# Graph network: edge-list adjacency build, then GCN, SAGE, GRU and decoder

A Trainium2 kernel in raw Bass, and a series of changes to it. Each change is traced through the code, then its result is given.

The first block builds one dense table in HBM, `W_adj` with edge weights, and starts another, `C_adj` with edge counts, whose adds Pool finishes in the second block. The sync engine zeroes them by DMA while 49 batches of 2048 edges pass through the vector engine, which compares keys, and the tensor engine, which sums duplicates in PSUM; Pool then adds one column of 128 cells per indirect DMA, duplicates being sent to a spare region. Semaphores order the steps: `w_zeroed` and `c_zeroed` for the zeroing, `cell_set` for each batch's indices, and `w_added` and `c_added` between groups of adds. The second block runs the layer stages, streaming table rows through a nine-slot ring into matmuls over 49 chunks of 128 nodes, with DVE, ScalarE and Pool finishing units of four chunks. Node features are kept in `x_nm`, `h_nm` and `h_fm`, with chunks padded from 49 to 52.

## The inputs

The reference program's inputs, by name, type and shape:

~~~text
x: float32 [6250, 128]
src: int32 [100000]
dst: int32 [100000]
edge_attr_8: float32 [100000, 8]
edge_weight: float32 [100000]
L0_gnn_W1: float32 [128, 128]
L0_gnn_b1: float32 [128]
L0_gnn_W2: float32 [128, 128]
L0_gnn_b2: float32 [128]
L0_gnn_W3: float32 [128, 128]
L0_gnn_b3: float32 [128]
L0_gnn_Wl: float32 [128, 128]
L0_gnn_bl: float32 [128]
L1_gnn_W1_self: float32 [128, 128]
L1_gnn_W1_neigh: float32 [128, 128]
L1_gnn_b1: float32 [128]
L1_gnn_W2_self: float32 [128, 128]
L1_gnn_W2_neigh: float32 [128, 128]
L1_gnn_b2: float32 [128]
L2_gnn_enc_w1: float32 [128, 128]
L2_gnn_enc_b1: float32 [128]
L2_gnn_enc_w2: float32 [128, 128]
L2_gnn_enc_b2: float32 [128]
L2_gnn_conv_w: float32 [5, 128, 128]
L2_gnn_gru_wih: float32 [384, 128]
L2_gnn_gru_whh: float32 [384, 128]
L2_gnn_gru_bih: float32 [384]
L2_gnn_gru_bhh: float32 [384]
L2_gnn_dec_w1: float32 [128, 128]
L2_gnn_dec_b1: float32 [128]
L2_gnn_dec_w2: float32 [128, 128]
L2_gnn_dec_b2: float32 [128]
L3_gnn_W: float32 [128, 128]
L3_gnn_b: float32 [128]
~~~

## The kernel

This version passes the check below. Parts that the changes do not touch are left out, as marked.

~~~python
from contextlib import ExitStack, contextmanager
import concourse.bass as bass
from concourse import mybir
F32, BF16, F16 = mybir.dt.float32, mybir.dt.bfloat16, mybir.dt.float16
I32, U16 = mybir.dt.int32, mybir.dt.uint16
ALU, ACT, AX = mybir.AluOpType, mybir.ActivationFunctionType, mybir.AxisListType.X
ds = bass.ds
P = 128
D = 128
N = 6250
E = 100000
CHUNKS = -(-N // P)
NP = CHUNKS * P
TAIL = N - (CHUNKS - 1) * P
STEPS = 5
EPS = 1e-5
ARENA = 49000
TB = 16
B = P * TB
NB = -(-E // B)
TILES = NB * TB
EDGES = TILES * P
EQ_PAIR = (TB + 1) * P
EQ_FAR = TB * P
EQ_SLOT = EQ_FAR * (TB // 2 + 1)
DUMP = NP * NP
SPARE = P * TB
ZONES = 13
FILL_FROM = 18
HALF_UP = (CHUNKS + 1) // 2
C_RUN, C_CUTS = 1024, 12
C_RUNS = NP * CHUNKS // C_RUN // C_CUTS * C_CUTS
KEY_BIT = 0x20000000
BANK = 512
UC = 4
UNITS = -(-CHUNKS // UC)
PAD = UNITS * UC
BLOCKS = UNITS
SWEEPS = ((0, 4, 0), (4, 3, 4), (7, 3, 0), (10, 3, 4))
SLOT = 4 * BANK
LAP = 8
LAPS = (CHUNKS - 1) // LAP
USED0 = LAP
LN_SCALE = 1024.0
WEIGHTS = ("W1", "W2", "W3T", "Wl", "W1s", "W1n", "W2s", "W2n", "E1T", "E2T", "D1T", "D2T", "L3W",
           "wihT0", "wihT1", "wihT2", "whhT0", "whhT1", "whhT2", "cT0", "cT1", "cT2", "cT3", "cT4")
ROWS = ("b1", "b2", "bl", "sb1", "sb2", "db2", "b4")
COLS = ("b3", "eb1", "eb2", "bi0", "bi1", "bi2", "bh0", "bh1", "bh2", "db1")
def block_width(b):
    return min(BANK, NP - b * BANK)
def walk(eng, lead, main, after):
    lead(0, 0)
    main(0, 0)
    with eng.Fori(0, (UNITS - 1) // 2) as i:
        for q in (1, 0):
            j = 2 * i + (2 - q)
            lead(j, q)
            after(2 * i + (1 - q), 1 - q)
            main(j, q)
    after(UNITS - 1, 0)
def nothing(j, q):
    pass
class Count:
    def __init__(self, eng, sem):
        self.eng, self.sem, self.n, self.over = eng, sem, 0, None
    def mark(self, ins):
        ins.then_inc(self.sem, 1)
        self.n += 1
    def value(self, back=0):
        n = self.n - back
        return n if self.over is None else self.over[0] * self.over[1] + n
    def wait(self, back=0):
        self.eng.wait_ge(self.sem, self.value(back))
    @contextmanager
    def loop(self, start, end, per):
        base = self.n
        with self.eng.Fori(start, end) as i:
            self.over, self.n = (i, per), base - start * per
            yield i
            assert self.n == base - start * per + per, (self.n, base, per)
        self.over, self.n = None, base + (end - start) * per
def carve(arena):
    at = [0]
    def take(parts, shape, dtype):
        size = 1
        for s in shape:
            size *= s
        words = -(-size * (2 if dtype in (BF16, F16, U16) else 4) // 32) * 8
        ap = arena[0:parts, at[0]:at[0] + words]
        at[0] += words
        assert at[0] <= arena.shape[1], at[0]
        if dtype != F32:
            ap = ap.bitcast(dtype)
        ap = ap[:, 0:size]
        if len(shape) > 1:
            names = "abcd"[:len(shape)]
            ap = ap.rearrange(f"p ({' '.join(names)}) -> p {' '.join(names)}",
                              **{n: s for n, s in zip(names, shape)})
        return ap
    return take, at
def build_adjacency(nc, io, sems, persist, take, at, psum, c_added):
    W_adj, C_adj, keys = (io[k] for k in ("W_adj", "C_adj", "keys"))
    idx, cnt, deg, ident, zero = (persist[k] for k in ("idx", "cnt", "deg", "ident", "zero"))
    psS = psum[:, 0:2, :]
    psD = psum[:, 3, :]
    psZ = psum[0:ZONES, 4, 0:P]
    Eq = take(P, [2, EQ_SLOT], BF16)
    end = at[0]
# ... lines 109 to 111 left out
    cell, tmp = (take(P, [TILES], I32) for _ in range(2))
    row_ends = take(P, [2, TILES], I32)
    row_key, row_tmp = take(P, [TILES], I32), take(P, [TILES], I32)
    dst_f = take(P, [TILES], F32)
    at[0] = end
    key, flip, spare = (take(P, [TILES], I32) for _ in range(3))
    spare0 = take(P, [TB], I32)
    dlo, dhi = take(P, [TILES], BF16), take(P, [TILES], BF16)
    V = take(P, [TILES, 4], BF16)
    ones = take(P, [16], BF16)
    ramp, rampb = take(P, [P], F32), take(P, [P], BF16)
    pcol = take(P, [1], F32)
    upto = take(P, [P], BF16)
    krow = take(P, [2, B], F32)
    Et = take(P, [2, TB, P], BF16)
    ohl, ohh, ohv = take(P, [2, TB, P], BF16), take(P, [2, TB, CHUNKS], BF16), take(P, [2, TB, 4, CHUNKS], BF16)
    total, more = take(P, [2, TB], F32), take(P, [TB], F32)
    mask = take(P, [TB], I32)
    far, pool_tick = take(P, [ZONES], F32), take(P, [ZONES + 2], F32)
    farthest, zones = take(ZONES, [1], F32), take(ZONES, [1], I32)
    wsum = take(P, [TILES], F32)
    names = "rows_in edges_in ramps ident_set zero_set key_set keys_out far_set far_turned zones_set row_used " \
            "equal_set own_set batch_counted cell_set w_added dve_step merged hot_set dump_zeroed x_pad_set"
    s = {n: sems(n) for n in names.split()}
    row_in = [sems(f"row_in{i}") for i in range(2)]
    w_zeroed = [sems(f"w_zeroed{i}") for i in range(2)]
    c_zeroed = [sems(f"c_zeroed{i}") for i in range(2)]
    loaded = persist["loaded"]
    def row_start(j):
        return j * EQ_PAIR if j < TB // 2 else (TB - 1 - j) * EQ_PAIR + (j + 1) * P
    def block_of(j, i):
        at = row_start(j) + (i - j) * P
        return slice(at, at + P)
    def own_at(i):
        return i if i < TB // 2 else TB // 2 + TB - 1 - i
    block = nc.Block()
    with block:
        @block.sync
        def _(sp):
            sp.wait_ge(s["zero_set"], 1)
            sp.wait_ge(s["keys_out"], 16)
            W_rows = W_adj[0:DUMP, :].rearrange("(c p k) o -> p c (k o)", p=P, k=NP)
            halves = ((0, HALF_UP), (HALF_UP, CHUNKS))
            sp.dma_start(W_adj[DUMP:DUMP + SPARE, :].rearrange("(p c) o -> p (c o)", c=16),
                         zero[:, 0:16]).then_inc(s["dump_zeroed"], 16)
            for z in range(BLOCKS):
                at_, width = z * BANK, block_width(z)
                for u, (c0, c1) in enumerate(halves):
                    if z:
                        sp.wait_ge(w_zeroed[u], 16 * z)
                    sp.dma_start(W_rows[:, c0:c1, at_:at_ + width],
                                 zero[:, 0:width].unsqueeze(1).to_broadcast([P, c1 - c0, width])) \
                        .then_inc(w_zeroed[u], 16)
            z16 = zero.bitcast(F16)
            C_flat = C_adj[0:DUMP, :].rearrange("(p k) o -> p (k o)", p=P)
            C_parts = C_flat[:, 0:C_RUNS * C_RUN].rearrange("p (a b k) -> p a b k", a=C_CUTS, k=C_RUN)
            for a in range(C_CUTS):
                if a >= 2:
                    sp.wait_ge(c_zeroed[a % 2], 16 * (a // 2))
                sp.dma_start(C_parts[:, a], z16.unsqueeze(1).to_broadcast([P, C_RUNS // C_CUTS, C_RUN])) \
                    .then_inc(c_zeroed[a % 2], 16)
            for u in range(2):
                sp.wait_ge(w_zeroed[u], 16 * BLOCKS)
                sp.wait_ge(c_zeroed[u], 16 * (C_CUTS // 2))
            sp.dma_start(C_flat[:, C_RUNS * C_RUN:], z16[:, 0:NP * CHUNKS - C_RUNS * C_RUN]) \
                .then_inc(s["dump_zeroed"], 16)
            sp.dma_start(C_adj[DUMP:DUMP + SPARE, :].rearrange("(p c) o -> p (c o)", c=16),
                         z16[:, 0:16]).then_inc(s["dump_zeroed"], 16)
            sp.wait_ge(s["dump_zeroed"], 48)
            sp.wait_ge(s["batch_counted"], 1)
            x, x_nm = io["x"], persist["x_nm"]
            sp.dma_start(x_nm[:, 0:CHUNKS - 1, :],
                         x[0:(CHUNKS - 1) * P, :].rearrange("(c p) f -> p c f", p=P)).then_inc(loaded, 16)
            sp.wait_ge(s["x_pad_set"], 1)
            sp.dma_start(x_nm[0:TAIL, CHUNKS - 1, :], x[(CHUNKS - 1) * P:, :]).then_inc(loaded, 16)
            sp.dma_start(persist["weights"], io["weights"].rearrange("w p f -> p w f")).then_inc(loaded, 16)
            sp.dma_start(persist["rows"], io["rows"].rearrange("r f -> (r f)").unsqueeze(0)
                         .to_broadcast([P, len(ROWS) * D]).rearrange("p (r f) -> p r f", f=D)).then_inc(loaded, 16)
            sp.dma_start(persist["cols"], io["cols"]).then_inc(loaded, 16)
        @block.scalar
        def _(act):
            for to, of in ((row_ends[:, 0, :], io["src"]), (row_ends[:, 1, :], io["dst"])):
                act.dma_start(to, of.rearrange("(p t) -> p t", t=TILES)).then_inc(s["rows_in"], 16)
            for to, of in ((ends[:, 1, :], io["dst_t"]), (ends[:, 0, :], io["src_t"]), (w, io["ew_t"])):
                act.dma_start(to, of).then_inc(s["edges_in"], 16)
            act.wait_ge(s["key_set"], 1)
            act.dma_start(keys.rearrange("(p t) -> p t", t=TILES), row_key).then_inc(s["keys_out"], 16)
            act.wait_ge(s["keys_out"], 16)
            rows = keys.rearrange("(b e) -> b e", e=B)
            for b in range(NB):
                if b >= 2:
                    act.wait_ge(s["row_used"], b - 1)
                act.dma_start(krow[:, b % 2, :].bitcast(I32),
                              rows[b:b + 1, :].to_broadcast([P, B])).then_inc(row_in[b % 2], 16)
        @block.gpsimd
        def _(pool):
            for to, step in ((ramp, 0), (pcol, 1)):
                pool.iota(to, [[1, to.shape[1]]], base=0, channel_multiplier=step,
                          allow_small_or_imprecise_dtypes=True).then_inc(s["ramps"], 1)
            pool.iota(spare0, [[1, TB]], base=0, channel_multiplier=TB).then_inc(s["ramps"], 1)
            pool.iota(rest, [[P, TILES]], base=0, channel_multiplier=1,
                      allow_small_or_imprecise_dtypes=True).then_inc(s["ramps"], 1)
            pool.memset(pool_tick, 0.0).then_inc(s["ramps"], 1)
            pool.wait_ge(s["ramps"], 5)
            pool.memset(ident, 1.0).then_inc(s["ident_set"], 1)
            pool.wait_ge(s["ident_set"], 1)
            pool.affine_select(out=ident, in_=ident, compare_op=ALU.is_equal, fill=0.0, base=0,
                               pattern=[[-1, P]], channel_multiplier=1).then_inc(s["ident_set"], 1)
            pool.wait_ge(s["dump_zeroed"], 16)
            pool.wait_ge(s["zones_set"], 1)
            for b in range(NB):
                if b <= ZONES:
                    zeroed = 16 * BLOCKS if b == ZONES else \
                        pool.value_load(zones[b:b + 1, 0:1], min_val=16, max_val=16 * BLOCKS)
                    for u in range(2):
                        pool.wait_ge(w_zeroed[u], zeroed)
                    pool.tensor_tensor(pool_tick[:, b + 1:b + 2], pool_tick[:, 0:1], pool_tick[:, 0:1], ALU.add)
                pool.wait_ge(s["cell_set"], b + 1)
                if b:
                    pool.wait_ge(s["w_added"], 16 * TB * b)
                for j in range(TB):
                    add_column(pool, W_adj, idx, wsum, b * TB + j).then_inc(s["w_added"], 16)
                if b >= FILL_FROM:
                    c = b - FILL_FROM
                    if c == 0:
                        for u in range(2):
                            pool.wait_ge(c_zeroed[u], 16 * (C_CUTS // 2))
                        pool.wait_ge(s["dump_zeroed"], 48)
                    if c and c % TB == 0:
                        pool.wait_ge(c_added, 16 * c)
                    add_column(pool, C_adj, idx, cnt, c).then_inc(c_added, 16)
            pool.wait_ge(s["w_added"], 16 * TILES)
        @block.vector
        def _(dve):
            step = Count(dve, s["dve_step"])
            def link(ins):
                step.mark(ins)
                step.wait()
            dve.memset(zero, 0.0).then_inc(s["zero_set"], 1)
            dve.memset(persist["x_nm"][:, CHUNKS - 1:, :].rearrange("p a b -> p (a b)"), 0.0).then_inc(s["x_pad_set"], 1)
            def cells(to, of_src, of_dst, high, keep_high=None, keep_low=None):
                link(dve.tensor_scalar(to, of_src, float(CHUNKS), None, ALU.mult))
                link(dve.tensor_scalar(high, of_dst, 7, None, ALU.logical_shift_right))
                if keep_high is not None:
                    dve.tensor_copy(keep_high, high)
                link(dve.tensor_tensor(to, to, high, ALU.add))
                link(dve.tensor_scalar(to, to, 7, None, ALU.logical_shift_left))
                link(dve.tensor_scalar(high, of_dst, P - 1, None, ALU.bitwise_and))
                if keep_low is not None:
                    dve.tensor_copy(keep_low, high)
                link(dve.tensor_tensor(to, to, high, ALU.bitwise_or))
            dve.wait_ge(s["rows_in"], 32)
            cells(row_key, row_ends[:, 0, :], row_ends[:, 1, :], row_tmp)
            dve.tensor_scalar(row_key, row_key, KEY_BIT, None, ALU.bitwise_or).then_inc(s["key_set"], 1)
            dve.wait_ge(s["edges_in"], 48)
            link(dve.tensor_copy(dst_f[:, 0:ZONES * TB], ends[:, 1, 0:ZONES * TB]))
            dve.tensor_reduce(far, dst_f[:, 0:ZONES * TB].rearrange("p (b j) -> p b j", j=TB), AX, ALU.max) \
                .then_inc(s["far_set"], 1)
            cells(cell, ends[:, 0, :], ends[:, 1, :], tmp, dhi, dlo)
            dve.tensor_scalar(key, cell, KEY_BIT, None, ALU.bitwise_or)
            dve.wait_ge(s["far_turned"], 1)
            link(dve.tensor_reduce(farthest, psZ, AX, ALU.max))
            link(dve.tensor_copy(zones, farthest))
            link(dve.tensor_scalar(zones, zones, 9, None, ALU.logical_shift_right))
            dve.tensor_scalar(zones, zones, 16.0, 16.0, ALU.mult, ALU.add).then_inc(s["zones_set"], 1)
            dve.wait_ge(s["ramps"], 5)
            dve.tensor_scalar(V[:, :, 3], rest, E - 0.5, None, ALU.is_lt)
            link(dve.tensor_scalar(spare0, spare0, DUMP, None, ALU.bitwise_or))
            link(dve.tensor_copy(spare.bitcast(U16).rearrange("p (b j) -> p b j", j=2 * TB),
                                 spare0.bitcast(U16).unsqueeze(1).to_broadcast([P, NB, 2 * TB])))
            dve.tensor_tensor(flip, cell, spare, ALU.bitwise_xor)
            link(dve.tensor_copy(V[:, :, 0], w))
            link(dve.tensor_tensor(rest, w, V[:, :, 0], ALU.subtract))
            link(dve.tensor_copy(V[:, :, 1], rest))
            link(dve.tensor_tensor(rest, rest, V[:, :, 1], ALU.subtract))
            dve.tensor_copy(V[:, :, 2], rest)
            dve.memset(ones, 1.0)
            dve.tensor_copy(rampb, ramp)
            link(dve.tensor_scalar(upto, ramp, pcol[:, 0:1], None, ALU.is_ge))
            keyf = key.bitcast(F32)
            def compare(b, slot):
                dve.wait_ge(row_in[slot], 16 * (b // 2 + 1))
                if b >= 2:
                    dve.wait_ge(s["batch_counted"], b - 1)
                for j in range(TB):
                    at = row_start(j)
                    ins = dve.tensor_scalar(Eq[:, slot, at:at + (TB - j) * P], krow[:, slot, j * P:],
                                            keyf[:, b * TB + j:b * TB + j + 1], None, ALU.is_equal, ALU.add,
                                            accum_out=total[:, slot, j:j + 1])
                ins.then_inc(s["row_used"], 1)
                dve.tensor_tensor(ohl[:, slot], rampb.unsqueeze(1).to_broadcast([P, TB, P]),
                                  dlo[:, b * TB:(b + 1) * TB].unsqueeze(2).to_broadcast([P, TB, P]), ALU.is_equal)
                dve.tensor_tensor(ohh[:, slot], rampb[:, 0:CHUNKS].unsqueeze(1).to_broadcast([P, TB, CHUNKS]),
                                  dhi[:, b * TB:(b + 1) * TB].unsqueeze(2).to_broadcast([P, TB, CHUNKS]),
                                  ALU.is_equal).then_inc(s["hot_set"], 1)
                dve.wait_ge(s["row_used"], b + 1)
                half = TB // 2
                near = Eq[:, slot, 0:half * EQ_PAIR].rearrange("p (r f) -> p r f", f=EQ_PAIR)[:, :, 0:P]
                far = Eq[:, slot, EQ_FAR:EQ_FAR * (half + 1)].rearrange("p (r f) -> p r f", f=EQ_FAR)[:, :, 0:P]
                for first, own in ((0, near), (half, far)):
                    dve.tensor_tensor(Et[:, slot, first:first + half, :], own,
                                      upto.unsqueeze(1).to_broadcast([P, half, P]), ALU.mult)
                dve.wait_ge(s["hot_set"], b + 1)
                dve.tensor_tensor(ohv[:, slot], ohh[:, slot].unsqueeze(2).to_broadcast([P, TB, 4, CHUNKS]),
                                  V[:, b * TB:(b + 1) * TB, :].unsqueeze(3).to_broadcast([P, TB, 4, CHUNKS]),
                                  ALU.mult).then_inc(s["equal_set"], 1)
            def merge(b, slot):
                dve.wait_ge(s["batch_counted"], b + 1)
                sums = psS[:, slot, 0:TB * 5].rearrange("p (i c) -> p i c", c=5)
                at = slice(b * TB, (b + 1) * TB)
                dve.tensor_reduce(wsum[:, at], sums[:, :, 0:3], AX, ALU.add)
                dve.tensor_copy(cnt[:, at], sums[:, :, 3])
                dve.scalar_tensor_tensor(out=more, in0=sums[:, :, 4], scalar=-1.0, in1=total[:, slot, :], op0=ALU.mult,
                                         op1=ALU.add).then_inc(s["merged"], 1)
                dve.wait_ge(s["merged"], 3 * b + 1)
                dve.tensor_scalar(mask, more, 0.0, -1.0, ALU.is_equal, ALU.mult).then_inc(s["merged"], 1)
                dve.wait_ge(s["merged"], 3 * b + 2)
                dve.tensor_tensor(mask, mask, flip[:, at], ALU.bitwise_and).then_inc(s["merged"], 1)
                dve.wait_ge(s["merged"], 3 * b + 3)
                dve.tensor_tensor(idx[:, at], mask, spare[:, at], ALU.bitwise_xor).then_inc(s["cell_set"], 1)
            compare(0, 0)
            for b in range(NB):
                if b + 1 < NB:
                    compare(b + 1, (b + 1) % 2)
                merge(b, b % 2)
            parts = psD[:, 0:4 * CHUNKS].rearrange("p (c k) -> p c k", c=4)
            link(dve.tensor_copy(deg[:, 0:4, :], parts))
            link(dve.tensor_tensor(deg[:, 0, :], deg[:, 0, :], deg[:, 1, :], ALU.add))
            link(dve.tensor_tensor(deg[:, 0, :], deg[:, 0, :], deg[:, 2, :], ALU.add))
        @block.tensor
        def _(pe):
            pe.wait_ge(s["zero_set"], 1)
            pe.matmul(psD[:, 0:4 * CHUNKS], zero[:, 0:P], zero[:, 0:4 * CHUNKS], start=True, stop=False,
                      skip_group_check=True)
            pe.wait_ge(s["ident_set"], 2)
            pe.wait_ge(s["far_set"], 1)
            pe.transpose(psZ, far, ident).then_inc(s["far_turned"], 1)
            def batch(b, slot):
                pe.wait_ge(s["equal_set"], b + 1)
                if not isinstance(b, int) or b >= 2:
                    pe.wait_ge(s["cell_set"], b - 1)
                for i in range(TB):
                    for j in range(i + 1):
                        pe.matmul(psS[:, slot, 5 * i:5 * i + 4], Eq[:, slot, block_of(j, i)],
                                  V[:, ds(b * TB + j, 1), :].rearrange("p a c -> p (a c)"),
                                  start=(i == 0 and j == 0), stop=False, skip_group_check=True)
                    pe.matmul(psS[:, slot, 5 * i + 4:5 * i + 5], Et[:, slot, own_at(i), :], ones[:, 0:1],
                              start=False, stop=(i == TB - 1), skip_group_check=True)
                for j in range(TB):
                    ins = pe.matmul(psD[:, 0:4 * CHUNKS], ohl[:, slot, j, :],
                                    ohv[:, slot, j].rearrange("p c k -> p (c k)"),
                                    start=False, stop=False, skip_group_check=True)
                ins.then_inc(s["batch_counted"], 1)
            batch(0, 0)
            batch(1, 1)
            batch(2, 0)
            with pe.Fori(1, NB // 2) as i:
                for u in range(2):
                    batch(2 * i + 1 + u, 1 - u)
def add_column(pool, table, idx, values, t):
    return pool.indirect_dma_start(table, bass.IndirectOffsetOnAxis(idx[:, t:t + 1], 0), values[:, t:t + 1], None,
                                   compute_op=ALU.add)
def stage_list():
    stages = [("start", None, (True, None, True)), ("gcn", 0, (True, None, True)), ("gcn", 1, (True, None, True)),
              ("gcn", 2, (False, "ln", False)),
              ("sage", 0, None), ("split", 0, (False, 0, False)),
              ("sage", 1, None), ("encode", None, None), ("split", 1, (False, 1, False))]
    stages += [("gru", n, (False, 1, False)) for n in range(STEPS - 1)]
    return stages + [("gru", STEPS - 1, None), ("decode", None, (False, "ln", True)), ("last", None, None)]
class Bases:
    def __init__(self):
        self.products = self.read = self.seconds = 1
        self.features = self.inputs = self.gates = self.norms = 0
        self.used, self.sweep, self.selfs, self.sum_dve, self.sum_act = USED0, 0, 0, 0, 0
    def advance(self, name, arg, feeds):
        has = lambda *names: UNITS if name in names else 0
        self.products += has("gcn", "sage", "gru", "decode", "last", "encode")
        self.seconds += has("sage", "split", "decode", "encode") + (UNITS if (name, arg) in
                                                           [("gcn", 2)] + [("gru", n) for n in range(STEPS - 1)] else 0)
        self.features += UNITS if feeds else 0
        self.inputs += has("gcn", "sage", "last", "split")
        self.gates += has("gru")
        self.norms += UNITS if (name, arg) in (("gcn", 2), ("sage", 1)) or name in ("decode", "last") else 0
        self.read += has("gcn", "sage", "gru", "last")
def run_layers(nc, io, sems, persist, take, at, psum, c_added):
    W_adj, C_adj = io["W_adj"], io["C_adj"]
    idx, cnt, deg = persist["idx"], persist["cnt"], persist["deg"]
    top = at[0]
    ring32 = take(P, [LAP + 1, SLOT], F32)
    end = at[0]
    at[0] = top
    ring16 = take(P, [LAP + 1, SLOT], F16)
    h_fm = take(P, [PAD * P], F32)
    gate_r, gate_z, pre_n, new_n, diff = (take(P, [BANK], F32) for _ in range(5))
    at[0] = max(end, at[0])
    x_nm = persist["x_nm"]
    top = at[0]
    h_nm = take(P, [PAD, D], F32)
    at[0] = top
    h_parts = take(P, [2, PAD * P], F16)
    sum_fm = take(P, [PAD * P], F32)
    top = at[0]
# ... lines 414 to 418 left out
    work = take(P, [UC, D], F32)
    weights = persist["weights"]
    wt = {n: weights[:, i, :] for i, n in enumerate(WEIGHTS)}
    wih = weights[:, WEIGHTS.index("wihT0"):WEIGHTS.index("wihT0") + 3, :].rearrange("p w f -> p (w f)")
    rows = persist["rows"]
    row = {n: rows[:, i, :] for i, n in enumerate(ROWS)}
    cols = persist["cols"]
    col = {n: cols[:, i:i + 1] for i, n in enumerate(COLS)}
    br, bz = take(P, [1], F32), take(P, [1], F32)
    W3l, gates = take(P, [D], F32), take(P, [3 * D], F32)
    b3wide = unit_out[:, 0, 0, :]
    row3l = take(P, [D], F32)
    ident, ident16 = persist["ident"], take(P, [P], F16)
    dinv_w, dinv_c, rdeg, dmask = (take(P, [PAD], F32) for _ in range(4))
    stats, meanvar = take(P, [UC, 6], F32), take(P, [UC, 2], F32)
# ... lines 434 to 439 left out
    first_kept = take(P, [8], F32)
    loaded = persist["loaded"]
    names = "b3_spread deg_set deg_root consts_set out_written " \
            "products products_read seconds seconds_read inputs_set features_set chunk_used chunk_set selfs_added " \
            "sum_dve sum_act hi_set var_set std_set gates_set pre_set new_set unit_set kept dve_step " \
            "dve_stage act_stage ext_set peak_set probs_in probs_set"
    s = {n: sems("l_" + n) for n in names.split()}
    landed = [sems(f"landed{i}") for i in range(LAP + 1)]
    stages = stage_list()
    def unit(ap, j):
        return ap[:, ds(j * BANK, BANK)]
    def nodes(ap, j):
        return ap[:, ds(j * UC, UC), :]
    def bank_nm(b):
        return psum[:, b, :].rearrange("p (c f) -> p c f", f=D)
    block = nc.Block()
    with block:
        @block.gpsimd
        def _(pool):
            pool.memset(first_kept, 0.0).then_inc(s["kept"], 1)
            for c in range(NB - FILL_FROM, TILES):
                if c % TB == 0:
                    pool.wait_ge(c_added, 16 * c)
                add_column(pool, C_adj, idx, cnt, c).then_inc(c_added, 16)
            scales = 0
            for k, (name, arg, feeds) in enumerate(stages):
                if (name, arg) in (("gcn", 2), ("sage", 1)) or name == "decode":
                    before = units_before(stages, k)
                    bias = {"gcn": row["sb2"], "sage": None, "decode": row["b4"]}[name]
                    def keep(j, q):
                        pool.wait_ge(s["unit_set"], j + (before + 1))
                        if bias is None:
                            ins = pool.tensor_copy(nodes(x_nm, j), unit_out[:, q])
                        else:
                            ins = pool.tensor_tensor(nodes(x_nm, j), unit_out[:, q],
                                                     bias.unsqueeze(1).to_broadcast([P, UC, D]), ALU.add)
                        ins.then_inc(s["kept"], 1)
                    walk(pool, nothing, keep, nothing)
                if name == "split":
                    scales += 1
                    pool.wait_ge(s["ext_set"], scales)
                    pool.partition_all_reduce(peak, extremes, P, bass.bass_isa.ReduceOp.absmax) \
                        .then_inc(s["peak_set"], 1)
        @block.sync
        def _(sp):
            used, wide_before = USED0, True
            for _, _, feeds in stages:
                if feeds is None:
                    continue
                wide = feeds[0]
                table, ring = (W_adj, ring32) if wide else (C_adj, ring16)
                table = table[0:DUMP, :].rearrange("(r c) o -> r (c o)", c=NP)
                if wide_before and not wide:
                    sp.wait_ge(s["chunk_used"], used)
                    sp.wait_ge(c_added, 16 * TILES)
                wide_before = wide
                for first, n, _ in SWEEPS:
                    c0 = first * BANK
                    width = min(n * BANK, NP - c0)
                    def load(c, slot):
                        sp.dma_start(ring[:, slot, 0:width], table[ds(c * P, P), c0:c0 + width]) \
                            .then_inc(landed[slot], 16)
                    if used > CHUNKS:
                        sp.wait_ge(s["chunk_used"], used - CHUNKS + 1)
                    load(0, LAP)
                    with sp.Fori(0, LAPS) as i:
                        for u in range(LAP):
                            sp.wait_ge(s["chunk_used"], i * LAP + (used + u - LAP + 2))
                            load(i * LAP + (u + 1), u)
                    used += CHUNKS
            out = io["out"]
            norms = units_before(stages, len(stages) - 1)
            with sp.Fori(0, UNITS - 1) as j:
                sp.wait_ge(s["unit_set"], j + (norms + 1))
                sp.dma_start(out[ds(j * BANK, BANK), :].rearrange("(c p) f -> p c f", p=P),
                             nodes(h_nm, j)).then_inc(s["out_written"], 16)
            sp.wait_ge(s["unit_set"], norms + UNITS)
            sp.dma_start(out[(CHUNKS - 1) * P:, :], h_nm[0:TAIL, CHUNKS - 1, :]).then_inc(s["out_written"], 16)
            sp.wait_ge(s["out_written"], 16 * UNITS)
        @block.tensor
        def _(pe):
# ... lines 521 to 525 left out
            pe.matmul(psum[:, 5, 0:D], b3wide, wt["Wl"], start=True, stop=True).then_inc(s["chunk_used"], USED0)
            for k, (name, arg, feeds) in enumerate(stages):
                if k:
                    pe.wait_ge(s["dve_stage"], k)
                    pe.wait_ge(s["act_stage"], k)
                base_units, base_new = units_before(stages, k), new_before(stages, k)
                def wait_read(j, behind):
                    if isinstance(j, int) and j < behind:
                        return
                    if name in ("encode", "decode"):
                        pe.wait_ge(s["new_set"], j + (base_new + 1 - behind))
                    else:
                        pe.wait_ge(s["products_read"], j + (base.read + 1 - behind))
                def products(j, q):
# ... lines 540 to 560 left out
                    elif name == "gru":
                        wait_read(j, 1)
                        if feeds and not (isinstance(j, int) and j < 2):
                            pe.wait_ge(s["seconds_read"], j + (base.seconds - 1))
                        for gate in range(2):
# ... lines 566 to 572 left out
                def seconds(j, q):
                    def wait_second(behind):
                        if isinstance(j, int) and j < behind:
                            return
                        pe.wait_ge(s["seconds_read"], j + (base.seconds + 1 - behind))
# ... lines 578 to 595 left out
                    elif name == "decode":
# ... lines 597 to 601 left out
                        ins.then_inc(s["seconds"], 1)
                    elif name == "gru" and feeds:
                        pe.wait_ge(s["unit_set"], j + (base_units + 1))
                        if not (isinstance(j, int) and j == UNITS - 1):
                            pe.wait_ge(s["gates_set"], 2 * j + (2 * base.gates + 3))
                        else:
# ... lines 608 to 612 left out
                def chunk(c, slot, sweep, arrivals, begin=False, unit_of=None):
# ... lines 614 to 621 left out
                    for part in range(1 if wide else 2):
                        for b in range(n):
                            width = block_width(first + b)
                            lhs = chunk32[:, slot32, :] if wide else h_parts[:, part, ds(c * P, P)]
                            ins = pe.matmul(psum[:, bank + b, 0:width], lhs, ring[:, slot, b * BANK:b * BANK + width],
                                            start=begin and part == 0, stop=False, skip_group_check=True)
                    ins.then_inc(s["chunk_used"], 1)
                def own_features(sweep):
                    first, n, bank = SWEEPS[sweep]
                    for c in range(first * UC, min((first + n) * UC, CHUNKS)):
                        to = psum[:, bank + c // UC - first, c % UC * P:c % UC * P + P]
                        for part in range(1 if wide else 2):
                            lhs = h_nm[:, c, :] if wide else h_parts[:, part, c * P:(c + 1) * P]
                            ins = pe.matmul(to, lhs, ident if wide else ident16, start=False, stop=False,
                                            skip_group_check=True)
                    ins.then_inc(s["selfs_added"], 1)
# ... lines 638 to 648 left out
                feat = base.features
                def run(i, half, c0):
                    for u in range(4):
                        c = c0 + u
                        need = (i * 2 + (half + (u == 3))) + (feat + 1)
                        chunk(c, 4 * half + u, 0, 16 * i + 16 * (laps + 1), False, need)
# ... lines 655 to 696 left out
        def _(act):
# ... lines 698 to 700 left out
            act.activation(tick[:, 6:7], cols[:, 0:1], ACT.Copy).then_inc(s["new_set"], 1)
            act.activation(b3wide, col["b3"].to_broadcast([P, D]), ACT.Copy).then_inc(s["b3_spread"], 1)
            act.wait_ge(s["deg_set"], 2)
            act.activation(dinv_w, dinv_w, ACT.Sqrt).then_inc(s["deg_root"], 1)
# ... lines 705 to 749 left out
                def root(j):
                    act.wait_ge(s["var_set"], j + (base.norms + 1))
                    act.activation(std, meanvar[:, :, 1], ACT.Sqrt, bias=eps).then_inc(s["std_set"], 1)
# ... lines 753 to 808 left out
        def _(dve):
# ... lines 810 to 812 left out
            def link(ins):
                step.mark(ins)
                step.wait()
            def spread(ap):
                return ap.unsqueeze(2).to_broadcast([P, UC, D])
            def along(r):
                return r.unsqueeze(1).to_broadcast([P, UC, D])
# ... lines 820 to 844 left out
            for k, (name, arg, feeds) in enumerate(stages):
# ... lines 846 to 867 left out
                norm_at = [None]
                def two_parts(of, j):
                    hi, lo = (h_parts[:, p_, :].rearrange("p (c f) -> p c f", f=D)[:, ds(j * UC, UC), :]
                              for p_ in range(2))
                    link(dve.tensor_scalar(hi, of, LN_SCALE, None, ALU.mult))
                    dve.scalar_tensor_tensor(out=lo, in0=of, scalar=LN_SCALE, in1=hi, op0=ALU.mult,
                                             op1=ALU.subtract).then_inc(s["features_set"], 1)
                    dve.wait_ge(s["features_set"], j + (base.features + 1))
                def out_free(j, seconds_of=True, kept_of=True):
                    if isinstance(j, int) and j < 2:
                        return
                    if seconds_of:
                        dve.wait_ge(s["seconds"], j + (base.seconds - 1))
                    if kept_of:
                        dve.wait_ge(s["kept"], j + (kept - 1))
                def main(j, q):
# ... lines 884 to 919 left out
                    elif name == "sage":
# ... lines 921 to 927 left out
                        link(ins)
                        dve.tensor_tensor(work, work, own, ALU.add).then_inc(s["products_read"], 1)
                        dve.wait_ge(s["products_read"], j + (base.read + 1))
                        if arg == 0:
# ... lines 932 to 937 left out
                    elif name == "gru":
# ... lines 939 to 942 left out
                        dve.wait_ge(s["gates_set"], 2 * j + (2 * base.gates + 2))
                        dve.tensor_tensor(pre_n, pre_n, psum[:, 7, :], ALU.add).then_inc(s["products_read"], 1)
                        dve.wait_ge(s["new_set"], j + (base_new + 1))
                        link(dve.tensor_tensor(diff, unit(h_fm, j), new_n, ALU.subtract))
# ... lines 947 to 949 left out
                        if feeds:
                            dve.tensor_tensor(to, diff, new_n, ALU.add).then_inc(s["unit_set"], 1)
                        else:
                            link(dve.tensor_tensor(diff, diff, new_n, ALU.add))
# ... lines 954 to 977 left out
                if name == "split":
                    scales += 1
                    link(dve.tensor_reduce(extremes[:, 0:1], h_fm[:, 0:NP], AX, ALU.max))
                    dve.tensor_reduce(extremes[:, 1:2], h_fm[:, 0:NP], AX, ALU.min).then_inc(s["ext_set"], 1)
                    dve.wait_ge(s["peak_set"], scales)
                    link(dve.tensor_reduce(top_abs, peak, AX, ALU.max))
# ... lines 984 to 1028 left out
NEXT_GRU = {("split", 1): 0} | {("gru", n): n + 1 for n in range(STEPS - 1)}
def units_before(stages, k):
    return UNITS * sum((n, a) == ("gcn", 2) or n in ("sage", "gru", "decode") for n, a, _ in stages[:k])
def new_before(stages, k):
    return 1 + UNITS * sum(n in ("encode", "gru", "decode") for n, _, _ in stages[:k])
def hi_before(stages, k):
    return UNITS * sum(n in ("split", "decode") or (n == "gru" and f is not None) for n, _, f in stages[:k])
def marks_per_unit(name, arg, feeds):
    if name == "gcn":
        return 3 if arg == 2 else 0
    return {"start": 0, "sage": 3 if arg == 1 else 1, "last": 2, "split": 0, "encode": 0,
            "gru": 3 if feeds else 4, "decode": 5}[name]
def gnn_kernel(nc, io):
    with ExitStack() as ctx:
        arena = ctx.enter_context(nc.sbuf_tensor("arena", [P, ARENA], F32))
        psum = ctx.enter_context(nc.psum_tensor("psum", [P, 8, BANK], F32))
        def sems(name):
            return ctx.enter_context(nc.semaphore(name))
# ... lines 1047 to 1060 left out
def kernel(**inputs):
# ... lines 1062 to 1065 left out
    def padded(v, fill):
        return np.concatenate([v, np.full(EDGES - E, fill, v.dtype)])
    def by_tile(v):
        return np.ascontiguousarray(v.reshape(TILES, P).T)
# ... lines 1070 to 1090 left out
    io = {n: nc.dram_tensor(f"in_{n}", v.shape, mybir.dt.from_np(v.dtype), kind="ExternalInput").ap()
          for n, v in arrays.items()}
    io["out"] = nc.dram_tensor("out", (N, D), F32, kind="ExternalOutput").ap()
    io["W_adj"] = nc.dram_tensor("W_adj", (DUMP + SPARE, 1), F32, kind="Internal").ap()
    io["C_adj"] = nc.dram_tensor("C_adj", (DUMP + SPARE, 1), F16, kind="Internal").ap()
    io["keys"] = nc.dram_tensor("keys", (EDGES,), I32, kind="Internal").ap()
# ... lines 1097 to 1100 left out
~~~

## The check

Each version is built for the chip and then run in the instruction-level simulator with its race detector on. The run must end, and the outputs must be finite and agree with the reference within bounds. A version can fail by a data race (a PSUM bank conflict among them), a semaphore race, a deadlock, NaN or inf, wrong values, a read of memory that it has not written, or a refusal by the build. The simulator fills memory that was never written with NaN and refuses most reads of bytes that still belong to an earlier tile.

## Change 1, to the kernel above

~~~diff
--- before.py
+++ after.py
@@ -127,11 +127,11 @@
     ohl, ohh, ohv = take(P, [2, TB, P], BF16), take(P, [2, TB, CHUNKS], BF16), take(P, [2, TB, 4, CHUNKS], BF16)
     total, more = take(P, [2, TB], F32), take(P, [TB], F32)
     mask = take(P, [TB], I32)
-    far, pool_tick = take(P, [ZONES], F32), take(P, [ZONES + 2], F32)
+    far, pool_tick = take(P, [ZONES], F32), take(P, [1], F32)
     farthest, zones = take(ZONES, [1], F32), take(ZONES, [1], I32)
     wsum = take(P, [TILES], F32)
     names = "rows_in edges_in ramps ident_set zero_set key_set keys_out far_set far_turned zones_set row_used " \
-            "equal_set own_set batch_counted cell_set w_added dve_step merged hot_set dump_zeroed x_pad_set"
+            "equal_set own_set batch_counted cell_set w_added dve_step merged hot_set dump_zeroed"
     s = {n: sems(n) for n in names.split()}
     row_in = [sems(f"row_in{i}") for i in range(2)]
     w_zeroed = [sems(f"w_zeroed{i}") for i in range(2)]
@@ -182,7 +182,6 @@
             x, x_nm = io["x"], persist["x_nm"]
             sp.dma_start(x_nm[:, 0:CHUNKS - 1, :],
                          x[0:(CHUNKS - 1) * P, :].rearrange("(c p) f -> p c f", p=P)).then_inc(loaded, 16)
-            sp.wait_ge(s["x_pad_set"], 1)
             sp.dma_start(x_nm[0:TAIL, CHUNKS - 1, :], x[(CHUNKS - 1) * P:, :]).then_inc(loaded, 16)
             sp.dma_start(persist["weights"], io["weights"].rearrange("w p f -> p w f")).then_inc(loaded, 16)
             sp.dma_start(persist["rows"], io["rows"].rearrange("r f -> (r f)").unsqueeze(0)
@@ -211,8 +210,6 @@
             pool.iota(spare0, [[1, TB]], base=0, channel_multiplier=TB).then_inc(s["ramps"], 1)
             pool.iota(rest, [[P, TILES]], base=0, channel_multiplier=1,
                       allow_small_or_imprecise_dtypes=True).then_inc(s["ramps"], 1)
-            pool.memset(pool_tick, 0.0).then_inc(s["ramps"], 1)
-            pool.wait_ge(s["ramps"], 5)
             pool.memset(ident, 1.0).then_inc(s["ident_set"], 1)
             pool.wait_ge(s["ident_set"], 1)
             pool.affine_select(out=ident, in_=ident, compare_op=ALU.is_equal, fill=0.0, base=0,
@@ -225,7 +222,7 @@
                         pool.value_load(zones[b:b + 1, 0:1], min_val=16, max_val=16 * BLOCKS)
                     for u in range(2):
                         pool.wait_ge(w_zeroed[u], zeroed)
-                    pool.tensor_tensor(pool_tick[:, b + 1:b + 2], pool_tick[:, 0:1], pool_tick[:, 0:1], ALU.add)
+                    pool.memset(pool_tick, 0.0)
                 pool.wait_ge(s["cell_set"], b + 1)
                 if b:
                     pool.wait_ge(s["w_added"], 16 * TB * b)
@@ -248,7 +245,6 @@
                 step.mark(ins)
                 step.wait()
             dve.memset(zero, 0.0).then_inc(s["zero_set"], 1)
-            dve.memset(persist["x_nm"][:, CHUNKS - 1:, :].rearrange("p a b -> p (a b)"), 0.0).then_inc(s["x_pad_set"], 1)
             def cells(to, of_src, of_dst, high, keep_high=None, keep_low=None):
                 link(dve.tensor_scalar(to, of_src, float(CHUNKS), None, ALU.mult))
                 link(dve.tensor_scalar(high, of_dst, 7, None, ALU.logical_shift_right))
@@ -274,7 +270,7 @@
             link(dve.tensor_copy(zones, farthest))
             link(dve.tensor_scalar(zones, zones, 9, None, ALU.logical_shift_right))
             dve.tensor_scalar(zones, zones, 16.0, 16.0, ALU.mult, ALU.add).then_inc(s["zones_set"], 1)
-            dve.wait_ge(s["ramps"], 5)
+            dve.wait_ge(s["ramps"], 4)
             dve.tensor_scalar(V[:, :, 3], rest, E - 0.5, None, ALU.is_lt)
             link(dve.tensor_scalar(spare0, spare0, DUMP, None, ALU.bitwise_or))
             link(dve.tensor_copy(spare.bitcast(U16).rearrange("p (b j) -> p b j", j=2 * TB),
@@ -338,6 +334,8 @@
             link(dve.tensor_copy(deg[:, 0:4, :], parts))
             link(dve.tensor_tensor(deg[:, 0, :], deg[:, 0, :], deg[:, 1, :], ALU.add))
             link(dve.tensor_tensor(deg[:, 0, :], deg[:, 0, :], deg[:, 2, :], ALU.add))
+            x_pad = persist["x_nm"][:, CHUNKS:, :].rearrange("p a b -> p (a b)")
+            dve.memset(x_pad, 0.0)
         @block.tensor
         def _(pe):
             pe.wait_ge(s["zero_set"], 1)
~~~

This change shrinks `pool_tick` to one column that a `memset` rewrites, lowers the `ramps` count, drops `x_pad_set`, and moves the `x_nm` pad memset to the vector block's end, starting at `CHUNKS`. Two things are to be checked: whether every row of `x_nm` chunk `CHUNKS - 1` that is read has been written, and whether each `add_column` on `W_adj` stays ordered after its `w_zeroed` waits.

`TAIL` is 6250 - 48 * 128 = 106. The DMA into `x_nm[0:TAIL, CHUNKS - 1, :]` writes partitions 0 to 105 of chunk 48, and `x_pad` begins at chunk 49. Partitions 106 to 127 of chunk 48 are left without a writer in this block, while the layers' view `nodes(x_nm, j)` keeps all 128 partitions. That is a fault, but the layers come after the batch loop.

In that loop the `w_zeroed` waits stand on Pool's queue ahead of the `add_column` calls, so each add is issued behind them, and this order holds. The same lines issue `pool.memset(pool_tick, 0.0)` for `b` = 0 to 13, into one column, and none carries a `then_inc`. Before the second memset Pool waits on `cell_set` and `w_zeroed`, which DVE and DMAs raise; neither of them reports the first memset.

The Trainium skill, "GPSIMD Engine Reference", states that consecutive Pool instructions are no barrier between Q7 cores, and at `b` = 1 `pool_tick` is written a second time with no wait or drain that covers the first memset. A chip would not be harmed by this: each core rewrites its own partitions with zero and nothing reads them.

Verdict: it fails with a data race.

Result: the version failed with a data race.

~~~text
RaceCondition: Single-core race (core 0)
WRITE(arena) without proper synchronization with prior op WRITE(arena) which is Pool instruction #12, but this WRITE is only synchronized with Pool instructions through #11.
Prior Instruction I-268 :  PL Memset wait:S[w_zeroed1]>=R[Pool_tmp_load_arena_257] out=[dt.float32@arena_set+47760:[[49000, 128], [1, 1]]] mode=Const constant=0 
Current Instruction I-329 :  PL Memset wait:S[w_zeroed1]>=R[Pool_tmp_load_arena_318] out=[dt.float32@arena_set+47760:[[49000, 128], [1, 1]]] mode=Const constant=0 
~~~

## Change 2, to the kernel above

~~~diff
--- before.py
+++ after.py
@@ -182,7 +182,6 @@
             x, x_nm = io["x"], persist["x_nm"]
             sp.dma_start(x_nm[:, 0:CHUNKS - 1, :],
                          x[0:(CHUNKS - 1) * P, :].rearrange("(c p) f -> p c f", p=P)).then_inc(loaded, 16)
-            sp.wait_ge(s["x_pad_set"], 1)
             sp.dma_start(x_nm[0:TAIL, CHUNKS - 1, :], x[(CHUNKS - 1) * P:, :]).then_inc(loaded, 16)
             sp.dma_start(persist["weights"], io["weights"].rearrange("w p f -> p w f")).then_inc(loaded, 16)
             sp.dma_start(persist["rows"], io["rows"].rearrange("r f -> (r f)").unsqueeze(0)
~~~

This change removes the sync engine's wait on `x_pad_set` before the DMA that loads the last `TAIL` rows of `x` into `x_nm`. Two things are to be checked: whether the wait on `batch_counted` orders the vector engine's pad memset before that DMA, and whether later readers of `x_nm` are ordered after the memset as well as after `loaded`.

The pad memset is DVE's second instruction. After it come the operations chained by `link`, and then `compare(0, 0)`, whose last instruction raises `equal_set` to 1. PE's `batch(0, 0)` waits for that count, and its last matmul raises `batch_counted` to 1, which `sp.wait_ge(s["batch_counted"], 1)` needs before any load of `x`. DVE's queue is first in, first out, so the increment of `equal_set` on a later DVE compute instruction covers the memset as well, and the chain passes this on to the sync engine. The memset has landed before the DMA overwrites partitions 0 to 105 of chunk 48.

The five DMAs that raise `loaded`, 80 counts in all, are issued behind that same `batch_counted` wait. A reader that is ordered after them is therefore also ordered after the memset, which alone supplies partitions 106 to 127 of chunk 48 and the chunks from 49 on. The first load writes chunks 0 to 47, which the memset does not touch. `x_pad_set` still rises to 1, with nothing waiting on it.

Verdict: it passes the check.

Result: the version passed the check.

## Change 3, to the kernel above

~~~diff
--- before.py
+++ after.py
@@ -26,10 +26,8 @@
 DUMP = NP * NP
 SPARE = P * TB
 ZONES = 13
-FILL_FROM = 18
+FILL_FROM = 1
 HALF_UP = (CHUNKS + 1) // 2
-C_RUN, C_CUTS = 1024, 12
-C_RUNS = NP * CHUNKS // C_RUN // C_CUTS * C_CUTS
 KEY_BIT = 0x20000000
 BANK = 512
 UC = 4
@@ -127,7 +125,7 @@
     ohl, ohh, ohv = take(P, [2, TB, P], BF16), take(P, [2, TB, CHUNKS], BF16), take(P, [2, TB, 4, CHUNKS], BF16)
     total, more = take(P, [2, TB], F32), take(P, [TB], F32)
     mask = take(P, [TB], I32)
-    far, pool_tick = take(P, [ZONES], F32), take(P, [ZONES + 2], F32)
+    far, pool_tick = take(P, [ZONES], F32), take(P, [ZONES + 6], F32)
     farthest, zones = take(ZONES, [1], F32), take(ZONES, [1], I32)
     wsum = take(P, [TILES], F32)
     names = "rows_in edges_in ramps ident_set zero_set key_set keys_out far_set far_turned zones_set row_used " \
@@ -152,32 +150,24 @@
             sp.wait_ge(s["keys_out"], 16)
             W_rows = W_adj[0:DUMP, :].rearrange("(c p k) o -> p c (k o)", p=P, k=NP)
             halves = ((0, HALF_UP), (HALF_UP, CHUNKS))
+            C_rows = C_adj[0:DUMP, :].rearrange("(c p k) o -> p c (k o)", p=P, k=NP)
+            z16 = zero.bitcast(F16)
             sp.dma_start(W_adj[DUMP:DUMP + SPARE, :].rearrange("(p c) o -> p (c o)", c=16),
                          zero[:, 0:16]).then_inc(s["dump_zeroed"], 16)
+            sp.dma_start(C_adj[DUMP:DUMP + SPARE, :].rearrange("(p c) o -> p (c o)", c=16),
+                         z16[:, 0:16]).then_inc(s["dump_zeroed"], 16)
             for z in range(BLOCKS):
                 at_, width = z * BANK, block_width(z)
-                for u, (c0, c1) in enumerate(halves):
-                    if z:
-                        sp.wait_ge(w_zeroed[u], 16 * z)
-                    sp.dma_start(W_rows[:, c0:c1, at_:at_ + width],
-                                 zero[:, 0:width].unsqueeze(1).to_broadcast([P, c1 - c0, width])) \
-                        .then_inc(w_zeroed[u], 16)
-            z16 = zero.bitcast(F16)
-            C_flat = C_adj[0:DUMP, :].rearrange("(p k) o -> p (k o)", p=P)
-            C_parts = C_flat[:, 0:C_RUNS * C_RUN].rearrange("p (a b k) -> p a b k", a=C_CUTS, k=C_RUN)
-            for a in range(C_CUTS):
-                if a >= 2:
-                    sp.wait_ge(c_zeroed[a % 2], 16 * (a // 2))
-                sp.dma_start(C_parts[:, a], z16.unsqueeze(1).to_broadcast([P, C_RUNS // C_CUTS, C_RUN])) \
-                    .then_inc(c_zeroed[a % 2], 16)
+                for table, of, zeroed in ((W_rows, zero, w_zeroed), (C_rows, z16, c_zeroed)):
+                    for u, (c0, c1) in enumerate(halves):
+                        if z:
+                            sp.wait_ge(zeroed[u], 16 * z)
+                        sp.dma_start(table[:, c0:c1, at_:at_ + width],
+                                     of[:, 0:width].unsqueeze(1).to_broadcast([P, c1 - c0, width])) \
+                            .then_inc(zeroed[u], 16)
             for u in range(2):
                 sp.wait_ge(w_zeroed[u], 16 * BLOCKS)
-                sp.wait_ge(c_zeroed[u], 16 * (C_CUTS // 2))
-            sp.dma_start(C_flat[:, C_RUNS * C_RUN:], z16[:, 0:NP * CHUNKS - C_RUNS * C_RUN]) \
-                .then_inc(s["dump_zeroed"], 16)
-            sp.dma_start(C_adj[DUMP:DUMP + SPARE, :].rearrange("(p c) o -> p (c o)", c=16),
-                         z16[:, 0:16]).then_inc(s["dump_zeroed"], 16)
-            sp.wait_ge(s["dump_zeroed"], 48)
+                sp.wait_ge(c_zeroed[u], 16 * BLOCKS)
             sp.wait_ge(s["batch_counted"], 1)
             x, x_nm = io["x"], persist["x_nm"]
             sp.dma_start(x_nm[:, 0:CHUNKS - 1, :],
@@ -217,7 +207,7 @@
             pool.wait_ge(s["ident_set"], 1)
             pool.affine_select(out=ident, in_=ident, compare_op=ALU.is_equal, fill=0.0, base=0,
                                pattern=[[-1, P]], channel_multiplier=1).then_inc(s["ident_set"], 1)
-            pool.wait_ge(s["dump_zeroed"], 16)
+            pool.wait_ge(s["dump_zeroed"], 32)
             pool.wait_ge(s["zones_set"], 1)
             for b in range(NB):
                 if b <= ZONES:
@@ -233,12 +223,15 @@
                     add_column(pool, W_adj, idx, wsum, b * TB + j).then_inc(s["w_added"], 16)
                 if b >= FILL_FROM:
                     c = b - FILL_FROM
-                    if c == 0:
+                    if c % TB == 0:
+                        k = c // TB
+                        zeroed = pool.value_load(zones[k:k + 1, 0:1], min_val=16, max_val=16 * BLOCKS)
                         for u in range(2):
-                            pool.wait_ge(c_zeroed[u], 16 * (C_CUTS // 2))
-                        pool.wait_ge(s["dump_zeroed"], 48)
-                    if c and c % TB == 0:
-                        pool.wait_ge(c_added, 16 * c)
+                            pool.wait_ge(c_zeroed[u], zeroed)
+                        pool.tensor_tensor(pool_tick[:, ZONES + 2 + k:ZONES + 3 + k], pool_tick[:, 0:1],
+                                           pool_tick[:, 0:1], ALU.add)
+                        if c:
+                            pool.wait_ge(c_added, 16 * c)
                     add_column(pool, C_adj, idx, cnt, c).then_inc(c_added, 16)
             pool.wait_ge(s["w_added"], 16 * TILES)
         @block.vector
~~~

This change zeroes `C_adj` in column blocks interleaved with those of `W_adj`, and starts the `C_adj` adds at batch 1 behind `c_zeroed` waits taken from `zones`. Two things are to be checked: whether `zones[k:k + 1]` covers every `C_adj` block that the adds of group `k` touch, and whether `dump_zeroed` at 32 covers both spare regions before any add reaches them.

`C_rows` has the layout of `W_rows`. A cell is `src * NP + dst`, so block `z` holds destinations 512z to 512z + 511. In each half, block z + 1 is issued only after `zeroed[u]` reaches 16(z + 1), so that count means blocks 0 to z are done. `zones[k]` is 16 * (largest destination >> 9) + 16 over tiles 16k to 16k + 15. In this block `c` runs from 0 to 47, group `k` = 0, 1, 2 uses exactly those tiles, and its wait covers both halves. The ticks go to `pool_tick` columns 15, 16 and 17, once each.

Adds from `c` = 48 belong to the next block. There `load(0, LAP)` reads `W_adj` with no wait on `w_added`, so the kernel above already rests on the block's end joining the engines, and the sync engine's part includes `sp.wait_ge(c_zeroed[u], 16 * BLOCKS)`. The 48 adds raise `c_added` to 768, the count awaited at `c` = 48.

`dump_zeroed` is raised by two DMAs of 16, one per spare region. Pool's wait for 32 before the loop needs both in full.

Verdict: it passes the check.

Result: the version passed the check.
